# A change to a kernel

A Trainium2 kernel in Tile. Each change is traced through the code before it is run; then its result is given, and at the end why.

## The inputs

From the reference program:

~~~python
kernel_name = 'mk_conv_attn_hybrid_d4_conv_nhwc96_6cbbf9'
~~~

The reference program's inputs, by name, type and shape:

~~~text
x: float32 [4, 64, 64, 96]
L0_conv_W_in: float32 [384, 96]
L0_conv_conv_w: float32 [192, 192, 3, 3]
L0_conv_conv_b: float32 [192]
L0_conv_x_proj_w: float32 [38, 192]
L0_conv_dt_proj_w: float32 [192, 6]
L0_conv_dt_proj_b: float32 [192]
L0_conv_A_logs: float32 [192, 16]
L0_conv_Ds: float32 [192]
L0_conv_W_out: float32 [96, 192]
L1_conv_dw_kernel: float32 [3, 3, 1, 96]
L1_conv_dw_bias: float32 [96]
L1_conv_pw_kernel: float32 [1, 1, 96, 96]
L1_conv_pw_bias: float32 [96]
L1_conv_gamma: float32 [96]
L1_conv_beta: float32 [96]
L1_conv_moving_mean: float32 [96]
L1_conv_moving_var: float32 [96]
L2_attn_Wqkv: float32 [96, 288]
L2_attn_bqkv: float32 [288]
L2_attn_Wff: float32 [96, 96]
L2_attn_bff: float32 [96]
L2_ffn_W1: float32 [384, 96]
L2_ffn_b1: float32 [384]
L2_ffn_W2: float32 [96, 384]
L2_ffn_b2: float32 [96]
L3_attn_w1: float32 [192, 96]
L3_attn_bn1_gamma: float32 [192]
L3_attn_bn1_beta: float32 [192]
L3_attn_bn1_mean: float32 [192]
L3_attn_bn1_var: float32 [192]
L3_attn_r: float32 [192, 192]
L3_attn_i: float32 [192, 192]
L3_attn_rb: float32 [192]
L3_attn_ib: float32 [192]
L3_attn_w2: float32 [96, 192]
L3_attn_bn2_gamma: float32 [96]
L3_attn_bn2_beta: float32 [96]
L3_attn_bn2_mean: float32 [96]
L3_attn_bn2_var: float32 [96]
L3_ffn_W1: float32 [384, 96]
L3_ffn_b1: float32 [384]
L3_ffn_W2: float32 [96, 384]
L3_ffn_b2: float32 [96]
~~~

## The kernel

This version passes the check below. Parts that the changes do not touch are left out, as marked.

~~~python
from contextlib import ExitStack
from itertools import chain, islice
import numpy as np
import concourse.bass as bass
import concourse.tile as tile
from concourse import mybir
from concourse._compat import with_exitstack
F32 = mybir.dt.float32
F16 = mybir.dt.float16
F8 = mybir.dt.float8e5
AF = mybir.ActivationFunctionType
ALU = mybir.AluOpType
PSUM = bass.MemoryType.PSUM
DRAM = bass.MemoryType.DRAM
NB = 4
HW = 64
L = HW * HW
C = 96
DI = 192
NS = 16
NG = DI // 8
RK = 6
BLK = 512
NBLK = L // BLK
RPB = BLK // HW
HID = 384
N1 = 64
def conv_taps():
    return [(1, 1)] + [(y, x) for y in range(3) for x in range(3) if (y, x) != (1, 1)]
def tap_window(ky, kx, r0):
    dy, dx = ky - 1, kx - 1
    ra, rb = max(0, -dy - r0), min(RPB, HW - dy - r0)
    ca, cb = max(0, -dx), min(HW, HW - dx)
    return dy, dx, ra, rb, ca, cb
CH = 1024
NCH = L // CH
@with_exitstack
def layer0(ctx: ExitStack, tc: tile.TileContext, a: dict, x1):
    nc = tc.nc
    cp = ctx.enter_context(tc.tile_pool(name="a_const", bufs=1))
    big = ctx.enter_context(tc.tile_pool(name="a_big", bufs=1))
    wk = ctx.enter_context(tc.tile_pool(name="a_work", bufs=1))
    dr = ctx.enter_context(tc.tile_pool(name="a_dram", bufs=1, space=DRAM))
    ps = ctx.enter_context(tc.tile_pool(name="a_psum", bufs=1, space=PSUM))
    def const(name, shape, src):
        t = cp.tile(shape, F32, tag=name, name=name)
        nc.sync.dma_start(t, src)
        return t
    gavg = const("gavg", [C, C], a["gavg"])
    w_in = const("w_in", [C, 2 * DI], a["w_inT"])
    conv_w = const("conv_w", [C, 2, 9, DI], a["convT"])
    conv_b = const("conv_b", [C, 2], a["conv_b"])
    xproj = const("xproj", [C, 2, RK + 2 * NS], a["xprojT"])
    dt_w = const("dt_w", [RK, DI], a["dt_wT"])
    dt_b = const("dt_b", [C, 2], a["dt_b"])
    w_out = const("w_out", [C, 2, C], a["w_outT"])
    red = const("red", [128, 32], a["red"])
    d4 = const("d4", [C, 2], a["ds"])
    nega = const("nega", [128, NG], a["a_logs"])
    nc.vector.tensor_scalar(d4, d4, 4.0, None, ALU.mult)
    nc.scalar.activation(nega, nega, AF.Exp)
    one = cp.tile([C, 2], F32, tag="one", name="one")
    nc.vector.memset(one[:, 0:1], 1.0)
    nc.vector.memset(one[:, 1:2], -1.0)
    nc.vector.tensor_scalar(nega, nega, -1.0, None, ALU.mult)
    def dram(name, shape):
        return [dr.tile(shape, F32, tag=f"{name}{b}", name=f"{name}{b}") for b in range(NB)]
    delta_s = [dram("delta_s", [DI, L]), dram("deltaT_s", [DI, L])]
    du_s = [dram("du_s", [DI, L]), dram("duT_s", [DI, L])]
    bc_s = [dram("bc_s", [2 * NS, L]), dram("bcT_s", [2 * NS, L])]
    y_s = [dram("y_s", [DI, L]), dram("yT_s", [DI, L])]
    y2_s = dram("y2_s", [DI, L])
    ud_s = dram("ud_s", [DI, L])
    sz_s = dram("sz_s", [DI, L])
    def k2(name, shape=(C, BLK)):
        return wk.tile(list(shape), F32, tag="k2", name=name, bufs=8)
    def k10(name):
        return wk.tile([C, RPB + 2, HW], F32, tag="k10", name=name, bufs=2)
    def pre_psum(name, rows=C, cols=BLK):
        t = ps.tile([128, BLK], F32, tag="pre", name=name, bufs=3)
        return t[:rows, :cols]
    def turn(src, dst):
        n = src.shape[0]
        t = wk.tile([C, L], F32, tag="turn", name="turn")
        nc.sync.dma_start(t[:n, :], src)
        for q in range(NCH):
            o = wk.tile([C, CH], F32, tag="turned", name="turned")
            w = CH // HW
            nc.scalar.copy(
                o[:n, :].rearrange("p (w h) -> p w h", h=HW),
                t[:n, :].rearrange("p (h w) -> p w h", w=HW)[:, q * w : (q + 1) * w, :],
            )
            nc.sync.dma_start(dst[:, q * CH : (q + 1) * CH], o[:n, :])
    def natural_exp():
        tc.keep_in_program_order(nc.scalar.preload_act_table_set("natural_log_exp_and_others"))
    def pre(b):
        x = a["xT"][:, b * L : (b + 1) * L]
        stats = wk.tile([C, NBLK, 6], F32, tag="stats", name="stats")
        for i in range(NBLK):
            xs = k2("xs")
            nc.sync.dma_start(xs, x[:, i * BLK : (i + 1) * BLK])
            nc.vector.bn_stats(stats[:, i, :], xs)
        mv = wk.tile([C, 2], F32, tag="mv", name="mv")
        nc.vector.bn_aggr(mv, stats.rearrange("p a b -> p (a b)"))
        gn = wk.tile([C, 4], F32, tag="gn", name="gn", bufs=2)
        pm = pre_psum("pm", C, 1)
        nc.tensor.matmul(pm, lhsT=gavg, rhs=mv[:, 0:1], start=True, stop=True)
        nc.vector.tensor_copy(gn[:, 2:3], pm)
        nc.vector.tensor_tensor(gn[:, 3:4], mv[:, 0:1], gn[:, 2:3], ALU.subtract)
        nc.vector.tensor_tensor(gn[:, 3:4], gn[:, 3:4], gn[:, 3:4], ALU.mult)
        nc.vector.tensor_tensor(gn[:, 3:4], gn[:, 3:4], mv[:, 1:2], ALU.add)
        pv = pre_psum("pv", C, 1)
        nc.tensor.matmul(pv, lhsT=gavg, rhs=gn[:, 3:4], start=True, stop=True)
        nc.vector.tensor_scalar(gn[:, 3:4], pv, 1e-5, None, ALU.add)
        nc.scalar.activation(gn[:, 3:4], gn[:, 3:4], AF.Sqrt)
        nc.vector.reciprocal(gn[:, 0:1], gn[:, 3:4])
        nc.vector.tensor_tensor(gn[:, 1:2], gn[:, 2:3], gn[:, 0:1], ALU.mult)
        nc.vector.tensor_scalar(gn[:, 1:2], gn[:, 1:2], -1.0, None, ALU.mult)
        yield
        for i in range(NBLK):
            r0 = RPB * i
            lo, hi = max(r0 - 1, 0), min(r0 + RPB + 1, HW)
            n = hi - lo
            cols = slice(i * BLK, (i + 1) * BLK)
            xb = k10("xb")
            nc.sync.dma_start(
                xb[:, :n, :], x[:, lo * HW : hi * HW].rearrange("p (r w) -> p r w", w=HW)
            )
            nc.scalar.activation(
                xb[:, :n, :], xb[:, :n, :], AF.Identity, scale=gn[:, 0:1], bias=gn[:, 1:2]
            )
            xp = wk.tile([C, 2, RPB + 2, HW], F32, tag="xp", name="xp")
            for c in range(2):
                for ra, rb in ((0, 5), (5, n)):
                    p = pre_psum("p_xp", C, (rb - ra) * HW)
                    nc.tensor.matmul(
                        p, lhsT=w_in[:, c * C : (c + 1) * C], rhs=xb[:, ra:rb, :],
                        start=True, stop=True,
                    )
                    nc.scalar.copy(xp[:, c, ra:rb, :], p.rearrange("p (r w) -> p r w", w=HW))
            yield
            u = wk.tile([C, 2, BLK], F32, tag="u", name="u", bufs=2)
            for oc in range(2):
                p = pre_psum("p_conv").rearrange("p (r w) -> p r w", w=HW)
                todo = [(t, kc) for t in conv_taps() for kc in range(2)]
                for k, ((ky, kx), kc) in enumerate(todo):
                    dy, dx, ra, rb, ca, cb = tap_window(ky, kx, r0)
                    at = r0 + dy - lo
                    nc.tensor.matmul(
                        p[:, ra:rb, ca:cb],
                        lhsT=conv_w[:, kc, ky * 3 + kx, oc * C : (oc + 1) * C],
                        rhs=xp[:, kc, at + ra : at + rb, ca + dx : cb + dx],
                        start=(k == 0), stop=(k == len(todo) - 1),
                    )
                nc.scalar.activation(
                    u[:, oc, :], p.rearrange("p r w -> p (r w)"), AF.Silu,
                    bias=conv_b[:, oc : oc + 1],
                )
            for c in range(2):
                p = pre_psum("p_z")
                nc.tensor.matmul(
                    p, lhsT=w_in[:, DI + c * C : DI + (c + 1) * C],
                    rhs=xb[:, r0 - lo : r0 - lo + RPB, :], start=True, stop=True,
                )
                sz = k2("sz")
                nc.scalar.activation(sz, p, AF.Silu)
                nc.sync.dma_start(sz_s[b][c * C : (c + 1) * C, cols], sz)
            natural_exp()
            for c in range(2):
                ud = k2("ud")
                nc.scalar.mul(ud, u[:, c, :], d4[:, c : c + 1])
                nc.sync.dma_start(ud_s[b][c * C : (c + 1) * C, cols], ud)
            yield
            px = pre_psum("p_xd", RK + 2 * NS)
            for c in range(2):
                nc.tensor.matmul(
                    px, lhsT=xproj[:, c, :], rhs=u[:, c, :], start=(c == 0), stop=(c == 1)
                )
            xd = k2("xd", (RK + 2 * NS, BLK))
            nc.scalar.copy(xd, px)
            nc.sync.dma_start(bc_s[0][b][:, cols], xd[RK : RK + 2 * NS, :])
            for c in range(2):
                rows = slice(c * C, (c + 1) * C)
                p = pre_psum("p_dt")
                nc.tensor.matmul(p, lhsT=dt_w[:, rows], rhs=xd[:RK, :], start=True, stop=True)
                e = k2("e")
                r = k2("r")
                nc.scalar.activation(e, p, AF.Abs, bias=dt_b[:, c : c + 1])
                nc.scalar.activation(r, p, AF.Relu, bias=dt_b[:, c : c + 1])
                nc.scalar.activation(e, e, AF.Exp, scale=-1.0)
                w = k2("w")
                nc.scalar.activation(w, e, AF.Identity, bias=one[:, 0:1])
                lg = k2("lg")
                nc.scalar.activation(lg, w, AF.Ln)
                nc.scalar.activation(w, w, AF.Identity, bias=one[:, 1:2])
                nc.gpsimd.tensor_tensor(w, w, e, ALU.subtract)
                nc.gpsimd.tensor_tensor(r, r, lg, ALU.add)
                nc.gpsimd.tensor_tensor(r, r, w, ALU.subtract)
                nc.sync.dma_start(delta_s[0][b][rows, cols], r)
                du = k2("du")
                nc.gpsimd.tensor_tensor(du, r, u[:, c, :], ALU.mult)
                nc.sync.dma_start(du_s[0][b][rows, cols], du)
            yield
    def turns(b):
        turn(bc_s[0][b], bc_s[1][b])
        yield
        for c in range(2):
            rows = slice(c * C, (c + 1) * C)
            turn(delta_s[0][b][rows, :], delta_s[1][b][rows, :])
            yield
            turn(du_s[0][b][rows, :], du_s[1][b][rows, :])
            yield
    def turn_back(b):
        for c in range(2):
            rows = slice(c * C, (c + 1) * C)
            turn(y_s[1][b][rows, :], y2_s[b][rows, :])
            yield
    def post(b):
        for i in range(NBLK):
            cols = slice(i * BLK, (i + 1) * BLK)
            p = pre_psum("p_out")
            for c in range(2):
                rows = slice(c * C, (c + 1) * C)
                y, y2, u = k2("y_in"), k2("y2_in"), k2("u_in")
                nc.sync.dma_start(y, y_s[0][b][rows, cols])
                nc.sync.dma_start(y2, y2_s[b][rows, cols])
                nc.sync.dma_start(u, ud_s[b][rows, cols])
                nc.gpsimd.tensor_tensor(y, y, u, ALU.add)
                sz = k2("sz_in")
                nc.sync.dma_start(sz, sz_s[b][rows, cols])
                nc.gpsimd.tensor_tensor(y, y, y2, ALU.add)
                nc.gpsimd.tensor_tensor(y, y, sz, ALU.mult)
                nc.tensor.matmul(p, lhsT=w_out[:, c, :], rhs=y, start=(c == 0), stop=(c == 1))
            xr = k2("xr")
            nc.sync.dma_start(xr, a["xT"][:, b * L + i * BLK : b * L + (i + 1) * BLK])
            nc.vector.tensor_tensor(xr, p, xr, ALU.add)
            nc.scalar.activation(xr, xr, AF.Relu)
            nc.sync.dma_start(x1[b][:, cols], xr)
            yield
    def chunk(q):
        return slice(q * CH, (q + 1) * CH)
    def load(b, g, o):
        rows = slice(g * 8, (g + 1) * 8)
        dl, du = [], []
        for q in range(NCH):
            for dst, src, n, tag, bufs in ((dl, delta_s, "dl", "dl", 7), (du, du_s, "B", "B", 8)):
                t = big.tile([128, CH], F32, tag=tag, name=n, bufs=bufs)
                nc.sync.dma_start(
                    t, src[o][b][rows, chunk(q)].unsqueeze(0).broadcast_to([NS, 8, CH])
                )
                dst.append(t)
        return dl, du
    def inputs(du, rep):
        for q in range(NCH):
            nc.gpsimd.tensor_tensor(du[q], du[q], rep[q], ALU.mult)
    def decay(g, dl, q):
        pa = ps.tile([128, CH], F32, tag="pa", name="pa", bufs=2)
        nc.scalar.activation(pa, dl[q], AF.Exp, scale=nega[:, g : g + 1])
        return pa
    def scan(b, g, o, dl, B, rep, beside):
        rows = slice(g * 8, (g + 1) * 8)
        S = []
        for q in range(NCH):
            pa = decay(g, dl, q)
            s = big.tile([128, CH], F32, tag="S", name="S", bufs=6)
            nc.vector.tensor_tensor_scan(
                s, pa, B[q], S[-1][:, CH - 1 : CH] if S else 0.0, ALU.mult, ALU.add
            )
            S.append(s)
        beside()
        last = None
        for q in reversed(range(NCH)):
            if q < NCH - 1:
                pa = decay(g, dl, q)
            nc.vector.tensor_tensor_scan(
                B[q][:, ::-1], pa[:, ::-1], B[q][:, ::-1],
                last[:, 0:1] if last is not None else 0.0, ALU.mult, ALU.add,
            )
            last = B[q]
            nc.vector.tensor_tensor(S[q], S[q], B[q], ALU.add)
            nc.gpsimd.tensor_tensor(S[q], S[q], rep[q], ALU.mult)
            if q % 2 == 1:
                py = ps.tile([128, BLK], F32, tag="py", name="py")
            for k in range(2):
                at = 32 * (2 * (q % 2) + k)
                nc.tensor.matmul(
                    py[at : at + 32, :], lhsT=red, rhs=S[q][:, k * BLK : (k + 1) * BLK],
                    start=True, stop=True,
                )
            if q % 2 == 0:
                ys = wk.tile([128, BLK], F32, tag="ys", name="ys", bufs=2)
                nc.scalar.copy(ys, py)
                for j in range(4):
                    i = 2 * q + j
                    nc.sync.dma_start(
                        y_s[o][b][rows, i * BLK : (i + 1) * BLK], ys[32 * j : 32 * j + 8, :]
                    )
    def replicas(b, o):
        both = []
        for k in range(2):
            both.append([])
            for q in range(NCH):
                t = big.tile([128, CH], F32, tag=f"rep{k}", name=f"rep{k}", bufs=NCH)
                nc.sync.dma_start(
                    t, bc_s[o][b][k * NS : (k + 1) * NS, chunk(q)].unsqueeze(1).broadcast_to([NS, 8, CH])
                )
                both[k].append(t)
        return both
    halves = [(b, o) for b in range(NB) for o in ((0, 1) if b < NB - 1 else (1, 0))]
    phases = [(b, g, o) for b, o in halves for g in range(NG)]
    def beside_half(h):
        b, o = halves[h]
        first = h % 2 == 0
        steps = []
        if h == 0:
            steps.append((turns(0), 5))
        if first and b > 0:
            steps += [(turn_back(b - 1), 2), (post(b - 1), NBLK)]
        if first and b + 1 < NB:
            steps.append((before[b + 1], NBLK + 1 if b == 0 else 1))
        if not first and b + 1 < NB:
            steps.append((before[b + 1], 2 * NBLK if b == 0 else 3 * NBLK))
            steps.append((turns(b + 1), 5))
        if not first and b + 1 == NB:
            steps.append((turn_back(b), 2))
        return steps
    before = [pre(b) for b in range(NB)]
    for _ in before[0]:
        pass
    rep = replicas(*halves[0])
    loaded = load(*phases[0])
    inputs(loaded[1], rep[0])
    for n, (b, g, o) in enumerate(phases):
        if g == 0:
            steps = beside_half(n // NG)
            aside = chain(*(islice(s, k) for s, k in steps))
            n_aside = sum(k for _, k in steps)
            done = 0
        nxt = phases[n + 1] if n + 1 < len(phases) else None
        ahead = []
        def beside():
            nonlocal done
            if nxt is not None:
                ahead.append(replicas(nxt[0], nxt[2]) if g == NG - 1 else rep)
                ahead.append(load(*nxt))
                inputs(ahead[1][1], ahead[0][0])
            while done < min(n_aside, -(-n_aside * (g + 1) // (NG - 3))):
                next(aside)
                done += 1
        scan(b, g, o, *loaded, rep[1], beside)
        if ahead:
            rep, loaded = ahead
    for _ in post(NB - 1):
        pass
@with_exitstack
def layers123(ctx: ExitStack, tc: tile.TileContext, a: dict, x1, out):
    nc = tc.nc
    cp = ctx.enter_context(tc.tile_pool(name="b_const", bufs=1))
    big = ctx.enter_context(tc.tile_pool(name="b_big", bufs=2))
    setup = ExitStack()
    tmp = setup.enter_context(tc.tile_pool(name="b_setup", bufs=4))
    ps = ctx.enter_context(tc.tile_pool(name="b_psum", bufs=6, space=PSUM))
    def psum(name, rows=128, cols=BLK, tag="mm", bufs=6):
        return ps.tile([128, BLK], F32, tag=tag, name=name, bufs=bufs)[:rows, :cols]
    turn = [0]
    def evacuate(dst, src, relu=False):
        turn[0] ^= 1
        if turn[0]:
            nc.scalar.activation(dst, src, AF.Relu if relu else AF.Copy)
        elif relu:
            nc.vector.tensor_scalar(dst, src, 0.0, None, ALU.max)
        else:
            nc.vector.tensor_copy(dst, src)
    def const(name, shape, src):
        t = cp.tile(shape, F32, tag=name, name=name)
        nc.sync.dma_start(t, src)
        return t
    def scratch(name, shape):
        return tmp.tile(shape, F32, tag="w_tmp", name=name)
# ... lines 380 to 384 left out
    def rsqrt(t, eps):
        nc.vector.tensor_scalar(t, t, eps, None, ALU.add)
        nc.scalar.activation(t, t, AF.Sqrt)
        nc.vector.reciprocal(t, t)
# ... lines 389 to 391 left out
    taps = cp.tile([C, 9, C], F32, tag="taps", name="taps")
    for t in range(9):
        nc.vector.tensor_scalar(taps[:, t, :], pw, dw[:, t : t + 1], None, ALU.mult)
    l1s = cp.tile([C, 2], F32, tag="l1s", name="l1s")
# ... lines 396 to 410 left out
    def quantised(name, shape, src):
        t = scratch(name + "_f", shape)
        nc.sync.dma_start(t, src)
        q = cp.tile(shape, F8, tag=name, name=name)
        nc.vector.tensor_copy(q, t, saturate=False)
        return q
    def ffn_weights(n):
        w1 = quantised(f"w1_{n}", [C, HID], a[f"{n}_W1T"])
        w2 = quantised(f"w2_{n}", [128, 3, C], a[f"{n}_W2T"])
        biases = []
        for k, shape in (("b1", [128, 3]), ("b2", [C, 1])):
            q = quantised(f"{k}q_{n}", shape, a[f"{n}_{k}"])
            t = cp.tile(shape, F32, tag=f"{k}_{n}", name=f"{k}_{n}")
            nc.vector.tensor_copy(t, q)
            biases.append(t)
        return w1, w2, *biases
    ffn2 = ffn_weights("L2")
    ffn3 = ffn_weights("L3")
    w1s = cp.tile([C + 1, DI], F32, tag="w1s", name="w1s")
# ... lines 430 to 439 left out
    filt = cp.tile([128, DI], F32, tag="filt", name="filt")
    nc.sync.dma_start(filt[0:N1, :], a["rd"].broadcast_to([N1, DI]))
    nc.sync.dma_start(filt[N1:128, :], a["idg"].broadcast_to([N1, DI]))
    imp = cp.tile([128, DI], F32, tag="imp", name="imp")
# ... lines 444 to 450 left out
    s2 = cp.tile([C, 2], F32, tag="s2", name="s2")
# ... lines 452 to 457 left out
    wk = ctx.enter_context(tc.tile_pool(name="b_work", bufs=2))
    def blk(i):
        return slice(i * BLK, (i + 1) * BLK)
    def b16(name):
        return big.tile([128, L], F32, tag="b16", name=name, bufs=2)
# ... lines 463 to 479 left out
    def layernorm(t, dst):
        xc = dst if dst.dtype == F32 else b16("xc")[:C, :]
        for h in range(2):
            half = range(h * NBLK // 2, (h + 1) * NBLK // 2)
            pv = psum("p_var", 128, 16, tag="acc", bufs=2)
            for i in half:
# ... lines 486 to 488 left out
                sq = wk.tile([C, BLK], F32, tag="sq", name="sq")
# ... lines 490 to 496 left out
            rs = wk.tile([128, 16], F32, tag="rs", name="rs")
# ... lines 498 to 515 left out
    def attention(t):
# ... lines 517 to 519 left out
        for i in range(NBLK):
# ... lines 521 to 524 left out
            lt = wk.tile([128, 4, C + 1], F32, tag="lt", name="lt")
# ... lines 526 to 532 left out
        def small(name, rows, cols=C):
            return wk.tile([rows, cols], F32, tag="at", name=name, bufs=4)
        def product(name, rows, lhsT, rhs):
            p = psum("p_" + name, rows, C)
            nc.tensor.matmul(p, lhsT=lhsT, rhs=rhs, start=True, stop=True)
            return p
# ... lines 539 to 548 left out
        bias = wk.tile([C, 1], F32, tag="at_bias", name="at_bias")
# ... lines 550 to 558 left out
    def feed_forward(t, weights, done=None):
        w1, w2, b1, b2 = weights
        q = wk.tile([C, L], F8, tag="q8", name="q8", bufs=1)
        layernorm(t, q)
        for i in range(NBLK):
            y = wk.tile([128, 3, BLK], F16, tag="y16", name="y16")
# ... lines 565 to 572 left out
            h = wk.tile([128, 3, BLK], F8, tag="h8", name="h8")
# ... lines 574 to 579 left out
            z = wk.tile([C, BLK], F16, tag="z16", name="z16")
# ... lines 581 to 585 left out
    def spectral(t):
# ... lines 587 to 591 left out
        for hc in range(3):
            hs = slice(hc * N1, (hc + 1) * N1)
            hb = big.tile([128, N1, N1], F32, tag="hb", name="hb", bufs=2)
# ... lines 595 to 607 left out
            z = big.tile([128, N1, N1], F32, tag="z", name="z", bufs=3)
# ... lines 609 to 618 left out
        os_ = [
            big.tile([128, N1, C // 2], F32, tag="hb", name=f"o{k}", bufs=2) for k in range(2)
        ]
        for k0 in range(0, N1, 4):
            if k0 % 8 == 0:
                tw = wk.tile([128, 8, 128], F32, tag="tw", name="tw")
# ... lines 625 to 633 left out
            ya = wk.tile([128, 4, 128], F32, tag="ya", name="ya")
            yb = wk.tile([N1, 4, 128], F32, tag="yb", name="yb")
# ... lines 636 to 643 left out
        vs = [big.tile([128, N1 // 2, C], F32, tag="z", name=f"v{k}", bufs=3) for k in range(2)]
# ... lines 645 to 660 left out
        for n0 in range(0, N1, 8):
            tw = wk.tile([128, 8, N1], F32, tag="itw", name="itw")
# ... lines 663 to 670 left out
            o = wk.tile([C, 8, N1], F32, tag="o_bn", name="o_bn")
# ... lines 672 to 675 left out
    for b in range(NB):
        t = big.tile([C, L], F32, tag="t", name="t", bufs=2)
# ... lines 678 to 680 left out
        spectral(t)
        def store(i):
            nc.sync.dma_start(out[:, b * L + i * BLK : b * L + (i + 1) * BLK], t[:, blk(i)])
        feed_forward(t, ffn3, store)
def kernel_body(tc: tile.TileContext, a: dict, out):
    with tc.tile_pool(name="x1", bufs=1, space=DRAM) as dr:
        x1 = [dr.tile([C, L], F32, tag=f"x1_{b}", name=f"x1_{b}") for b in range(NB)]
        layer0(tc, a, x1)
        layers123(tc, a, x1, out)
def host_layout(i):
    f = lambda v: np.ascontiguousarray(v)
    cols = lambda v, n: f(v.reshape(n, -1).T)
# ... lines 693 to 741 left out
    turn = lambda k: np.exp(2j * np.pi * (k % L) / L)
    def pairs(m, axis):
        return f(
            np.concatenate(
                [np.concatenate([m.real, m.imag], axis), np.concatenate([-m.imag, m.real], axis)]
            ).astype(np.float32)
        )
# ... lines 749 to 756 left out
def kernel(**inputs):
# ... lines 758 to 761 left out
    for name, v in host_layout({k: np.asarray(v) for k, v in inputs.items()}).items():
        arrays[f"in_{name}"] = v
        args[name] = nc.dram_tensor(
            f"in_{name}", v.shape, mybir.dt.from_np(v.dtype), kind="ExternalInput"
        ).ap()
    out = nc.dram_tensor("out_0", (C, NB * L), F32, kind="ExternalOutput").ap()
# ... lines 768 to 772 left out
~~~

## The check

Each version is built for the chip and then run in the instruction-level simulator with its race detector on. The run must end, and the outputs must be finite and agree with the reference within bounds. A version can fail by a data race, a semaphore race, a deadlock, NaN or inf, wrong values, a read of memory that it has not written, or a refusal by the build. The simulator fills memory that was never written with NaN and refuses most reads of bytes that still belong to an earlier tile. Tile gives a tile its slot at its first write; tiles of one tag take their slots in the order in which the code first writes them, while other ready work may be reordered; a deadlock over slots is found when the kernel is built. The race detector takes semaphore waits and drains, with what follows from them, as order. Queue order serves between TensorE's matmuls and transposes, except in the row-tile case below; on another engine it does not order a compute instruction's write after an earlier compute instruction's read, whatever the distance. It also counts as data races, when nothing orders them, two engines on one PSUM bank and 32-partition quadrant, reads included; two matmuls from different row tiles of one tiling mode into one bank and quadrant; and two Pool instructions in which different Q7 cores both read or both write the same 16 partitions, the cores being counted from each operand's start partition. A wait on an engine's compute instruction covers its earlier compute instructions. Most reads of SBUF or PSUM bytes last written under another tensor's name are refused, padding included.

## Change 1, to the kernel above

~~~diff
--- before.py
+++ after.py
@@ -1,5 +1,4 @@
 from contextlib import ExitStack
-from itertools import chain, islice
 import numpy as np
 import concourse.bass as bass
 import concourse.tile as tile
@@ -73,283 +72,412 @@
     ud_s = dram("ud_s", [DI, L])
     sz_s = dram("sz_s", [DI, L])
     def k2(name, shape=(C, BLK)):
-        return wk.tile(list(shape), F32, tag="k2", name=name, bufs=8)
+        return wk.tile(list(shape), F32, tag="k2", name=name, bufs=11)
     def k10(name):
         return wk.tile([C, RPB + 2, HW], F32, tag="k10", name=name, bufs=2)
     def pre_psum(name, rows=C, cols=BLK):
         t = ps.tile([128, BLK], F32, tag="pre", name=name, bufs=3)
         return t[:rows, :cols]
+    ordered = [False]
+    def natural_exp():
+        ins = nc.scalar.preload_act_table_set("natural_log_exp_and_others")
+        if not ordered[0]:
+            tc.keep_in_program_order(ins)
     def turn(src, dst):
         n = src.shape[0]
+        yield "short"
         t = wk.tile([C, L], F32, tag="turn", name="turn")
         nc.sync.dma_start(t[:n, :], src)
         for q in range(NCH):
-            o = wk.tile([C, CH], F32, tag="turned", name="turned")
+            yield "short"
+            o = wk.tile([C, CH], F32, tag="turned", name="turned", bufs=2)
             w = CH // HW
             nc.scalar.copy(
                 o[:n, :].rearrange("p (w h) -> p w h", h=HW),
                 t[:n, :].rearrange("p (h w) -> p w h", w=HW)[:, q * w : (q + 1) * w, :],
             )
-            nc.sync.dma_start(dst[:, q * CH : (q + 1) * CH], o[:n, :])
-    def natural_exp():
-        tc.keep_in_program_order(nc.scalar.preload_act_table_set("natural_log_exp_and_others"))
+            nc.scalar.dma_start(dst[:, q * CH : (q + 1) * CH], o[:n, :])
     def pre(b):
         x = a["xT"][:, b * L : (b + 1) * L]
         stats = wk.tile([C, NBLK, 6], F32, tag="stats", name="stats")
-        for i in range(NBLK):
-            xs = k2("xs")
-            nc.sync.dma_start(xs, x[:, i * BLK : (i + 1) * BLK])
-            nc.vector.bn_stats(stats[:, i, :], xs)
+        for i in range(0, NBLK, 2):
+            yield "short"
+            for k in (i, i + 1):
+                xs = k2("xs")
+                nc.sync.dma_start(xs, x[:, k * BLK : (k + 1) * BLK])
+                nc.vector.bn_stats(stats[:, k, :], xs)
+        yield "short"
         mv = wk.tile([C, 2], F32, tag="mv", name="mv")
         nc.vector.bn_aggr(mv, stats.rearrange("p a b -> p (a b)"))
         gn = wk.tile([C, 4], F32, tag="gn", name="gn", bufs=2)
         pm = pre_psum("pm", C, 1)
         nc.tensor.matmul(pm, lhsT=gavg, rhs=mv[:, 0:1], start=True, stop=True)
+        yield "short"
         nc.vector.tensor_copy(gn[:, 2:3], pm)
         nc.vector.tensor_tensor(gn[:, 3:4], mv[:, 0:1], gn[:, 2:3], ALU.subtract)
         nc.vector.tensor_tensor(gn[:, 3:4], gn[:, 3:4], gn[:, 3:4], ALU.mult)
         nc.vector.tensor_tensor(gn[:, 3:4], gn[:, 3:4], mv[:, 1:2], ALU.add)
         pv = pre_psum("pv", C, 1)
         nc.tensor.matmul(pv, lhsT=gavg, rhs=gn[:, 3:4], start=True, stop=True)
+        yield "short"
         nc.vector.tensor_scalar(gn[:, 3:4], pv, 1e-5, None, ALU.add)
+        yield "long"
         nc.scalar.activation(gn[:, 3:4], gn[:, 3:4], AF.Sqrt)
+        natural_exp()
+        yield "short"
         nc.vector.reciprocal(gn[:, 0:1], gn[:, 3:4])
         nc.vector.tensor_tensor(gn[:, 1:2], gn[:, 2:3], gn[:, 0:1], ALU.mult)
         nc.vector.tensor_scalar(gn[:, 1:2], gn[:, 1:2], -1.0, None, ALU.mult)
-        yield
+        def rows_of(i):
+            r0 = RPB * i
+            return r0, max(r0 - 1, 0), min(r0 + RPB + 1, HW)
+        def load_x(i):
+            _, lo, hi = rows_of(i)
+            xb = k10("xb")
+            nc.sync.dma_start(
+                xb[:, : hi - lo, :], x[:, lo * HW : hi * HW].rearrange("p (r w) -> p r w", w=HW)
+            )
+            return xb
+        nxt = load_x(0)
+        late = []
         for i in range(NBLK):
-            r0 = RPB * i
-            lo, hi = max(r0 - 1, 0), min(r0 + RPB + 1, HW)
+            r0, lo, hi = rows_of(i)
             n = hi - lo
             cols = slice(i * BLK, (i + 1) * BLK)
-            xb = k10("xb")
-            nc.sync.dma_start(
-                xb[:, :n, :], x[:, lo * HW : hi * HW].rearrange("p (r w) -> p r w", w=HW)
-            )
+            def store(dst, src):
+                late.append((dst, src))
+            def flush():
+                for dst, src in late:
+                    nc.sync.dma_start(dst, src)
+                late.clear()
+            yield "short"
+            flush()
+            xb = nxt
             nc.scalar.activation(
                 xb[:, :n, :], xb[:, :n, :], AF.Identity, scale=gn[:, 0:1], bias=gn[:, 1:2]
             )
+            if i + 1 < NBLK:
+                nxt = load_x(i + 1)
             xp = wk.tile([C, 2, RPB + 2, HW], F32, tag="xp", name="xp")
-            for c in range(2):
-                for ra, rb in ((0, 5), (5, n)):
+            parts = ((0, 5), (5, n))
+            def project(c):
+                ps_ = []
+                for ra, rb in parts:
                     p = pre_psum("p_xp", C, (rb - ra) * HW)
                     nc.tensor.matmul(
                         p, lhsT=w_in[:, c * C : (c + 1) * C], rhs=xb[:, ra:rb, :],
                         start=True, stop=True,
                     )
+                    ps_.append(p)
+                return ps_
+            def projected(c, ps_):
+                for (ra, rb), p in zip(parts, ps_):
                     nc.scalar.copy(xp[:, c, ra:rb, :], p.rearrange("p (r w) -> p r w", w=HW))
-            yield
+            p0 = project(0)
+            yield "short"
+            projected(0, p0)
+            p1 = project(1)
+            yield "short"
+            projected(1, p1)
             u = wk.tile([C, 2, BLK], F32, tag="u", name="u", bufs=2)
-            for oc in range(2):
-                p = pre_psum("p_conv").rearrange("p (r w) -> p r w", w=HW)
+            def conv(oc):
+                p = pre_psum("p_conv")
+                pr = p.rearrange("p (r w) -> p r w", w=HW)
                 todo = [(t, kc) for t in conv_taps() for kc in range(2)]
                 for k, ((ky, kx), kc) in enumerate(todo):
                     dy, dx, ra, rb, ca, cb = tap_window(ky, kx, r0)
                     at = r0 + dy - lo
                     nc.tensor.matmul(
-                        p[:, ra:rb, ca:cb],
+                        pr[:, ra:rb, ca:cb],
                         lhsT=conv_w[:, kc, ky * 3 + kx, oc * C : (oc + 1) * C],
                         rhs=xp[:, kc, at + ra : at + rb, ca + dx : cb + dx],
                         start=(k == 0), stop=(k == len(todo) - 1),
                     )
-                nc.scalar.activation(
-                    u[:, oc, :], p.rearrange("p r w -> p (r w)"), AF.Silu,
-                    bias=conv_b[:, oc : oc + 1],
-                )
-            for c in range(2):
+                return p
+            def gate(c):
                 p = pre_psum("p_z")
                 nc.tensor.matmul(
                     p, lhsT=w_in[:, DI + c * C : DI + (c + 1) * C],
                     rhs=xb[:, r0 - lo : r0 - lo + RPB, :], start=True, stop=True,
                 )
+                return p
+            pc = [conv(0)]
+            yield "short"
+            pc.append(conv(1))
+            yield "short"
+            pz = [gate(0)]
+            yield "long"
+            nc.scalar.activation(u[:, 0, :], pc[0], AF.Silu, bias=conv_b[:, 0:1])
+            pz.append(gate(1))
+            nc.scalar.activation(u[:, 1, :], pc[1], AF.Silu, bias=conv_b[:, 1:2])
+            for c in range(2):
                 sz = k2("sz")
-                nc.scalar.activation(sz, p, AF.Silu)
-                nc.sync.dma_start(sz_s[b][c * C : (c + 1) * C, cols], sz)
+                nc.scalar.activation(sz, pz[c], AF.Silu)
+                nc.scalar.dma_start(sz_s[b][c * C : (c + 1) * C, cols], sz)
             natural_exp()
+            yield "short"
             for c in range(2):
                 ud = k2("ud")
                 nc.scalar.mul(ud, u[:, c, :], d4[:, c : c + 1])
-                nc.sync.dma_start(ud_s[b][c * C : (c + 1) * C, cols], ud)
-            yield
+                nc.scalar.dma_start(ud_s[b][c * C : (c + 1) * C, cols], ud)
             px = pre_psum("p_xd", RK + 2 * NS)
             for c in range(2):
                 nc.tensor.matmul(
                     px, lhsT=xproj[:, c, :], rhs=u[:, c, :], start=(c == 0), stop=(c == 1)
                 )
+            yield "short"
             xd = k2("xd", (RK + 2 * NS, BLK))
             nc.scalar.copy(xd, px)
-            nc.sync.dma_start(bc_s[0][b][:, cols], xd[RK : RK + 2 * NS, :])
-            for c in range(2):
-                rows = slice(c * C, (c + 1) * C)
+            nc.scalar.dma_start(bc_s[0][b][:, cols], xd[RK : RK + 2 * NS, :])
+            def step(c):
                 p = pre_psum("p_dt")
-                nc.tensor.matmul(p, lhsT=dt_w[:, rows], rhs=xd[:RK, :], start=True, stop=True)
-                e = k2("e")
-                r = k2("r")
+                nc.tensor.matmul(
+                    p, lhsT=dt_w[:, c * C : (c + 1) * C], rhs=xd[:RK, :], start=True, stop=True
+                )
+                return p
+            def exponentials(c, p):
+                e, r = k2("e"), k2("r")
                 nc.scalar.activation(e, p, AF.Abs, bias=dt_b[:, c : c + 1])
                 nc.scalar.activation(r, p, AF.Relu, bias=dt_b[:, c : c + 1])
                 nc.scalar.activation(e, e, AF.Exp, scale=-1.0)
-                w = k2("w")
+                return e, r
+            def logarithms(e):
+                w, lg = k2("w"), k2("lg")
                 nc.scalar.activation(w, e, AF.Identity, bias=one[:, 0:1])
-                lg = k2("lg")
                 nc.scalar.activation(lg, w, AF.Ln)
                 nc.scalar.activation(w, w, AF.Identity, bias=one[:, 1:2])
+                return w, lg
+            def sums(c, e, r, w, lg):
+                rows = slice(c * C, (c + 1) * C)
                 nc.gpsimd.tensor_tensor(w, w, e, ALU.subtract)
                 nc.gpsimd.tensor_tensor(r, r, lg, ALU.add)
+                yield "short"
                 nc.gpsimd.tensor_tensor(r, r, w, ALU.subtract)
-                nc.sync.dma_start(delta_s[0][b][rows, cols], r)
+                store(delta_s[0][b][rows, cols], r)
                 du = k2("du")
                 nc.gpsimd.tensor_tensor(du, r, u[:, c, :], ALU.mult)
-                nc.sync.dma_start(du_s[0][b][rows, cols], du)
-            yield
+                store(du_s[0][b][rows, cols], du)
+            pd = step(0)
+            yield "short"
+            e0, r0_ = exponentials(0, pd)
+            pd = step(1)
+            yield "short"
+            w0, lg0 = logarithms(e0)
+            yield "short"
+            e1, r1 = exponentials(1, pd)
+            for k in sums(0, e0, r0_, w0, lg0):
+                yield k
+                flush()
+                w1, lg1 = logarithms(e1)
+            yield "short"
+            flush()
+            for k in sums(1, e1, r1, w1, lg1):
+                yield k
+        yield "short"
+        flush()
     def turns(b):
-        turn(bc_s[0][b], bc_s[1][b])
-        yield
+        yield from turn(bc_s[0][b], bc_s[1][b])
         for c in range(2):
             rows = slice(c * C, (c + 1) * C)
-            turn(delta_s[0][b][rows, :], delta_s[1][b][rows, :])
-            yield
-            turn(du_s[0][b][rows, :], du_s[1][b][rows, :])
-            yield
+            yield from turn(delta_s[0][b][rows, :], delta_s[1][b][rows, :])
+            yield from turn(du_s[0][b][rows, :], du_s[1][b][rows, :])
     def turn_back(b):
         for c in range(2):
             rows = slice(c * C, (c + 1) * C)
-            turn(y_s[1][b][rows, :], y2_s[b][rows, :])
-            yield
+            yield from turn(y_s[1][b][rows, :], y2_s[b][rows, :])
     def post(b):
+        def load(i, c):
+            rows, cols = slice(c * C, (c + 1) * C), slice(i * BLK, (i + 1) * BLK)
+            ts = []
+            for name, src in (("y_in", y_s[0]), ("u_in", ud_s), ("y2_in", y2_s), ("sz_in", sz_s)):
+                t = k2(name)
+                nc.sync.dma_start(t, src[b][rows, cols])
+                ts.append(t)
+            return ts
+        yield "short"
+        held = load(0, 0)
         for i in range(NBLK):
             cols = slice(i * BLK, (i + 1) * BLK)
             p = pre_psum("p_out")
             for c in range(2):
-                rows = slice(c * C, (c + 1) * C)
-                y, y2, u = k2("y_in"), k2("y2_in"), k2("u_in")
-                nc.sync.dma_start(y, y_s[0][b][rows, cols])
-                nc.sync.dma_start(y2, y2_s[b][rows, cols])
-                nc.sync.dma_start(u, ud_s[b][rows, cols])
+                yield "short"
+                y, u, y2, sz = held
+                if (i, c) != (NBLK - 1, 1):
+                    held = load(i + c, 1 - c)
                 nc.gpsimd.tensor_tensor(y, y, u, ALU.add)
-                sz = k2("sz_in")
-                nc.sync.dma_start(sz, sz_s[b][rows, cols])
                 nc.gpsimd.tensor_tensor(y, y, y2, ALU.add)
+                yield "short"
                 nc.gpsimd.tensor_tensor(y, y, sz, ALU.mult)
                 nc.tensor.matmul(p, lhsT=w_out[:, c, :], rhs=y, start=(c == 0), stop=(c == 1))
             xr = k2("xr")
             nc.sync.dma_start(xr, a["xT"][:, b * L + i * BLK : b * L + (i + 1) * BLK])
+            yield "short"
             nc.vector.tensor_tensor(xr, p, xr, ALU.add)
             nc.scalar.activation(xr, xr, AF.Relu)
-            nc.sync.dma_start(x1[b][:, cols], xr)
-            yield
+            nc.scalar.dma_start(x1[b][:, cols], xr)
     def chunk(q):
         return slice(q * CH, (q + 1) * CH)
-    def load(b, g, o):
-        rows = slice(g * 8, (g + 1) * 8)
-        dl, du = [], []
-        for q in range(NCH):
-            for dst, src, n, tag, bufs in ((dl, delta_s, "dl", "dl", 7), (du, du_s, "B", "B", 8)):
-                t = big.tile([128, CH], F32, tag=tag, name=n, bufs=bufs)
-                nc.sync.dma_start(
-                    t, src[o][b][rows, chunk(q)].unsqueeze(0).broadcast_to([NS, 8, CH])
-                )
-                dst.append(t)
-        return dl, du
-    def inputs(du, rep):
-        for q in range(NCH):
-            nc.gpsimd.tensor_tensor(du[q], du[q], rep[q], ALU.mult)
-    def decay(g, dl, q):
-        pa = ps.tile([128, CH], F32, tag="pa", name="pa", bufs=2)
-        nc.scalar.activation(pa, dl[q], AF.Exp, scale=nega[:, g : g + 1])
-        return pa
-    def scan(b, g, o, dl, B, rep, beside):
-        rows = slice(g * 8, (g + 1) * 8)
-        S = []
-        for q in range(NCH):
-            pa = decay(g, dl, q)
-            s = big.tile([128, CH], F32, tag="S", name="S", bufs=6)
-            nc.vector.tensor_tensor_scan(
-                s, pa, B[q], S[-1][:, CH - 1 : CH] if S else 0.0, ALU.mult, ALU.add
-            )
-            S.append(s)
-        beside()
-        last = None
-        for q in reversed(range(NCH)):
-            if q < NCH - 1:
-                pa = decay(g, dl, q)
-            nc.vector.tensor_tensor_scan(
-                B[q][:, ::-1], pa[:, ::-1], B[q][:, ::-1],
-                last[:, 0:1] if last is not None else 0.0, ALU.mult, ALU.add,
-            )
-            last = B[q]
-            nc.vector.tensor_tensor(S[q], S[q], B[q], ALU.add)
-            nc.gpsimd.tensor_tensor(S[q], S[q], rep[q], ALU.mult)
-            if q % 2 == 1:
-                py = ps.tile([128, BLK], F32, tag="py", name="py")
-            for k in range(2):
-                at = 32 * (2 * (q % 2) + k)
-                nc.tensor.matmul(
-                    py[at : at + 32, :], lhsT=red, rhs=S[q][:, k * BLK : (k + 1) * BLK],
-                    start=True, stop=True,
-                )
-            if q % 2 == 0:
-                ys = wk.tile([128, BLK], F32, tag="ys", name="ys", bufs=2)
-                nc.scalar.copy(ys, py)
-                for j in range(4):
-                    i = 2 * q + j
-                    nc.sync.dma_start(
-                        y_s[o][b][rows, i * BLK : (i + 1) * BLK], ys[32 * j : 32 * j + 8, :]
-                    )
-    def replicas(b, o):
-        both = []
-        for k in range(2):
-            both.append([])
-            for q in range(NCH):
-                t = big.tile([128, CH], F32, tag=f"rep{k}", name=f"rep{k}", bufs=NCH)
-                nc.sync.dma_start(
-                    t, bc_s[o][b][k * NS : (k + 1) * NS, chunk(q)].unsqueeze(1).broadcast_to([NS, 8, CH])
-                )
-                both[k].append(t)
-        return both
     halves = [(b, o) for b in range(NB) for o in ((0, 1) if b < NB - 1 else (1, 0))]
     phases = [(b, g, o) for b, o in halves for g in range(NG)]
-    def beside_half(h):
+    N = len(phases)
+    dls, Bs, Ss, reps, pys = {}, {}, {}, {}, {}
+    def load_delta(n, q):
+        if n < N:
+            b, g, o = phases[n]
+            t = dls[n, q] = big.tile([128, CH], F32, tag="dl", name="dl", bufs=6)
+            nc.sync.dma_start(
+                t, delta_s[o][b][g * 8 : g * 8 + 8, chunk(q)].unsqueeze(0).broadcast_to([NS, 8, CH])
+            )
+    def load_du(n, q):
+        if n < N:
+            b, g, o = phases[n]
+            t = Bs[n, q] = big.tile([128, CH], F32, tag="B", name="B", bufs=8)
+            nc.sync.dma_start(
+                t, du_s[o][b][g * 8 : g * 8 + 8, chunk(q)].unsqueeze(0).broadcast_to([NS, 8, CH])
+            )
+    def load_rep(h, k, q):
+        if h < len(halves):
+            b, o = halves[h]
+            t = reps[h, k, q] = big.tile([128, CH], F32, tag=f"rep{k}", name=f"rep{k}", bufs=NCH)
+            nc.sync.dma_start(
+                t,
+                bc_s[o][b][k * NS : (k + 1) * NS, chunk(q)].unsqueeze(1).broadcast_to([NS, 8, CH]),
+            )
+    def times_b(n, q):
+        if n < N:
+            nc.gpsimd.tensor_tensor(Bs[n, q], Bs[n, q], reps[n // NG, 0, q], ALU.mult)
+    def times_c(n, q):
+        if n >= 0:
+            nc.gpsimd.tensor_tensor(Ss[n, q], Ss[n, q], reps[n // NG, 1, q], ALU.mult)
+    def decay(n, q):
+        if n < N:
+            pa = ps.tile([128, CH], F32, tag="pa", name="pa", bufs=2)
+            g = phases[n][1]
+            nc.scalar.activation(pa, dls[n, q], AF.Exp, scale=nega[:, g : g + 1])
+            return pa
+    def reduce(n, q):
+        if n < 0:
+            return
+        if q % 2 == 1:
+            pys[n, q // 2] = ps.tile([128, BLK], F32, tag="py", name="py")
+        py = pys[n, q // 2]
+        for k in range(2):
+            at = 32 * (2 * (q % 2) + k)
+            nc.tensor.matmul(
+                py[at : at + 32, :], lhsT=red, rhs=Ss[n, q][:, k * BLK : (k + 1) * BLK],
+                start=True, stop=True,
+            )
+    def result(n, half):
+        if n < 0:
+            return
+        b, g, o = phases[n]
+        ys = wk.tile([128, BLK], F32, tag="ys", name="ys", bufs=2)
+        nc.scalar.copy(ys, pys.pop((n, half)))
+        for j in range(4):
+            i = 4 * half + j
+            nc.scalar.dma_start(
+                y_s[o][b][g * 8 : g * 8 + 8, i * BLK : (i + 1) * BLK], ys[32 * j : 32 * j + 8, :]
+            )
+    aside = iter(())
+    waiting = [None]
+    def pieces(n, most, long):
+        for _ in range(most):
+            if waiting[0] is None:
+                waiting[0] = next(aside, None)
+            if waiting[0] is None or (waiting[0] == "long" and not long):
+                return
+            waiting[0] = next(aside, None)
+    def surroundings(h):
         b, o = halves[h]
-        first = h % 2 == 0
-        steps = []
-        if h == 0:
-            steps.append((turns(0), 5))
-        if first and b > 0:
-            steps += [(turn_back(b - 1), 2), (post(b - 1), NBLK)]
-        if first and b + 1 < NB:
-            steps.append((before[b + 1], NBLK + 1 if b == 0 else 1))
-        if not first and b + 1 < NB:
-            steps.append((before[b + 1], 2 * NBLK if b == 0 else 3 * NBLK))
-            steps.append((turns(b + 1), 5))
-        if not first and b + 1 == NB:
-            steps.append((turn_back(b), 2))
-        return steps
-    before = [pre(b) for b in range(NB)]
-    for _ in before[0]:
+        if h % 2 == 0:
+            if h == 0:
+                yield from turns(0)
+            if b > 0:
+                yield from turn_back(b - 1)
+                yield from post(b - 1)
+            if b + 1 < NB:
+                yield from pre(b + 1)
+                yield from turns(b + 1)
+        elif b + 1 == NB:
+            yield from turn_back(b)
+    for _ in pre(0):
         pass
-    rep = replicas(*halves[0])
-    loaded = load(*phases[0])
-    inputs(loaded[1], rep[0])
-    for n, (b, g, o) in enumerate(phases):
-        if g == 0:
-            steps = beside_half(n // NG)
-            aside = chain(*(islice(s, k) for s, k in steps))
-            n_aside = sum(k for _, k in steps)
-            done = 0
-        nxt = phases[n + 1] if n + 1 < len(phases) else None
-        ahead = []
-        def beside():
-            nonlocal done
-            if nxt is not None:
-                ahead.append(replicas(nxt[0], nxt[2]) if g == NG - 1 else rep)
-                ahead.append(load(*nxt))
-                inputs(ahead[1][1], ahead[0][0])
-            while done < min(n_aside, -(-n_aside * (g + 1) // (NG - 3))):
-                next(aside)
-                done += 1
-        scan(b, g, o, *loaded, rep[1], beside)
-        if ahead:
-            rep, loaded = ahead
+    for q in range(NCH):
+        load_rep(0, 0, q)
+        load_du(0, q)
+        load_delta(0, q)
+        times_b(0, q)
+    for q in range(NCH):
+        load_rep(0, 1, q)
+        load_du(1, q)
+    with tc.manual_schedule():
+        ordered[0] = True
+        pa = decay(0, 0)
+        last = {}
+        for n in range(N + 1):
+            h = n // NG
+            end = n == N
+            for q in range(NCH):
+                if q == 0:
+                    load_du(n + 1, 3) if n > 0 else None
+                if q < 2:
+                    load_delta(n + 1, q)
+                if n % NG == 0 and n > 0 and q > 0:
+                    load_rep(h, 1, q - 1)
+                later = decay(n, q + 1) if q < 3 else decay(n, 2)
+                if q == 0:
+                    times_c(n - 1, 0)
+                times_b(n + 1, q)
+                if q == 0:
+                    result(n - 1, 1)
+                if q < 2:
+                    reduce(n - 1, 1 - q)
+                if q == 2:
+                    result(n - 1, 0)
+                if end:
+                    continue
+                s = Ss[n, q] = big.tile([128, CH], F32, tag="S", name="S", bufs=6)
+                nc.vector.tensor_tensor_scan(
+                    s, pa, Bs[n, q], Ss[n, q - 1][:, CH - 1 : CH] if q else 0.0, ALU.mult, ALU.add
+                )
+                if q < 3:
+                    pa = later
+                last[0] = later
+            if end:
+                break
+            if n % NG == 0 and n > 0:
+                load_rep(h, 1, 3)
+            if n % NG == 1 or n == 0:
+                if n % NG == 1:
+                    aside = surroundings(h)
+            for k, q in enumerate(reversed(range(NCH))):
+                if k < 2:
+                    load_delta(n + 1, 2 + k)
+                if k > 0:
+                    load_du(n + 2, k - 1)
+                if n % NG == NG - 2:
+                    load_rep(h + 1, 0, k)
+                if k == 1:
+                    pa, later = later, decay(n, 1)
+                elif k == 2:
+                    pa, later = later, decay(n, 0)
+                elif k == 3:
+                    pa, later = later, decay(n + 1, 0)
+                R = Bs[n, q]
+                nc.vector.tensor_tensor_scan(
+                    R[:, ::-1], pa[:, ::-1], R[:, ::-1],
+                    Bs[n, q + 1][:, 0:1] if k else 0.0, ALU.mult, ALU.add,
+                )
+                nc.vector.tensor_tensor(Ss[n, q], Ss[n, q], R, ALU.add)
+                if k > 0:
+                    times_c(n, q + 1)
+                if k > 1:
+                    reduce(n, q + 2)
+                pieces(n, 2 if k == 0 else 1, k == 0)
+            pa = later
+        for _ in aside:
+            pass
+    ordered[0] = False
     for _ in post(NB - 1):
         pass
 @with_exitstack
~~~

### Trace

1. The diff, hunk by hunk.
 - Imports: `chain, islice` go; no printed line of the new version uses either.
 - `k2` goes from 8 to 11 slots of 2 KiB, and `turned` from 1 to 2 slots of 4 KiB.
 - `natural_exp` moves up and orders its load only while `ordered[0]` is false.
 - `turn`, `pre`, `turns`, `turn_back` and `post` become fine-grained generators yielding "short" or "long". Several stores move to `nc.scalar.dma_start`, and others are deferred through `late` and `flush`.
 - `load`, `scan` and `replicas` become per-chunk helpers over `dls, Bs, Ss, reps, pys`. `dl` goes from 7 to 6 slots.
 - The main loop runs under `tc.manual_schedule()`. Side work comes from `surroundings(h)` through `pieces`.

2. SBUF space. `dl` 24, `B` 32, `S` 24 and both `rep` 32 make 112 KiB. Work: `k2` 22, `xb` 5, `turn` 16, `turned` 8, `xp` 5, `u` 8, `ys` 4, together 68. Constants are about 18, mostly `conv_w` at 2*9*192*4 = 13.8 KB. The sum is near 198 to 200 KiB against about 208 usable, so it fits.

3. PSUM banks. `pa` takes two banks by two slots = 4, `pre` takes 3 and `py` takes 1, in all 8. With `pa`, at q=3 `decay(n,2)` needs the slot of the q=2 scan, which precedes it. At k=1 `decay(n,1)` needs the slot read by the k=0 scan, which also precedes it. With `py`, `result(n - 1, 1)` copies out before `reduce(n - 1, 1)` takes the next tile at q=0. With `pre`, `pc` holds two and `pz[0]` the third; `gate(1)` comes after the Silu that frees `pc[0]`. These close.

4. `dl` with 6 slots. Four are loaded first, then (1,0) and (1,1) at n=0, q=0 and 1. `load_delta(1,2)` at k=0 needs a free one: tile (0,3) had its only read, `decay(0,3)`, at q=2. At k=1, (0,2) was last read at q=3. In the next phase (2,0) can take (0,1), last read at k=1, and (2,1) can take (0,0), last read at k=2. From a free pool this turns over.

5. `B` with 8 slots. Prologue: phases 0 and 1 fill all 8. At n=0, k=1, `load_du(2,0)` is written before the k=1 scan, which still reads `Bs[n, q + 1][:, 0:1]` = B(0,3). Can this cycle? The load waits on the sync queue for that scan. The scan is on VectorE and needs `decay(0,2)` and B(0,2), both earlier. No printed dependence leads from it back to the load, so per-engine order gives a wait and not a cycle. How strictly `manual_schedule` orders slot grants is not visible, so this remains a small risk.

6. `S` with 6 slots. At n=1, q=2 the seventh tile needs one of phase 0. Chunks 3 and 2 were reduced at k=2 and k=3 of n=0, chunks 1 and 0 at q=0 and q=1 of n=1. Free slots exist. `rep1` at n%24==0, q=1 follows `times_c(n - 1, 0)` at q=0. `rep0` at n%24==22 follows `times_b(n + 1, q)` in the forward loop. Both close.

7. Does the side work finish before its data is read? Each trip of the loop in `pieces` advances the generator by one yield, after a free first `next`. Calls per phase: `pieces(n, 2 if k == 0 else 1, k == 0)`, so 2+1+1+1 = 5 at most, fewer if a "long" waits.
 Work for h=0: `turns(0)` is 5 turns of 1+4 yields = 25. `pre(1)` opens with 4+1+1+1+1+1 = 9. Each block yields: the flush, after `project(0)`, after `project(1)`, after `conv(0)`, after `conv(1)`, the long one, after `natural_exp`, after `px`, after `step(0)`, after `step(1)`, after `logarithms(e0)`, one in the first `sums`, one after it, one in the second `sums`; that is 14. Eight blocks give 112, and the final flush 1, so `pre(1)` has 122. `turns(1)` adds 25. Total: 172.

8. Capacity. `aside = surroundings(h)` is set when `n % NG == 1`: at n=1 for h=0 and next at n=25 for h=1. Phases 1 to 24 offer at most 24*5 = 120 pieces, short of 172.
 Is the rest kept? At n=25 the name is rebound without draining. `surroundings(1)` has b=0, h odd and `b + 1 == NB` false, so it yields nothing. `for _ in aside: pass` stands at the indentation of `for n in range(N + 1)`, so it runs once, after all phases, on the last generator only. The unfinished generator is dropped.

9. What is lost. After 25 pieces for `turns(0)`, at most 95 remain for `pre(1)`: 9 for the opening and 86 for blocks. Six whole blocks take 84, so blocks 6 and 7 cannot finish their delta and du stores. `turns(1)` never starts, so `bcT_s1`, `deltaT_s1` and `duT_s1` have no writer at all.

10. Who reads them? At n=46 (46 % 24 = 22), `load_rep(2, 0, k)` reads `bc_s[0][1]`; at k=3 it reads chunk 3, columns 3072 to 4095, which are blocks 6 and 7. Block 6's `bc_s` store comes after its eighth yield, beyond the two pieces left. `load_du(48, k - 1)` is issued in the same phase, and chunk 3 of `du_s[0][1]` follows at n=47. These DRAM columns were never written. At n=70, `load_rep(3, ...)` reads `bcT_s1`, which nothing writes.

11. Does half 0 itself hold? `turns(0)` needs 25 pieces and is done by about n=5, well before n=22 reads `bc_s[1][0]`. So the first bad read belongs to image 1. For h=2 the load grows: 10 + 41 + 122 + 25 = 198 against 120, so images 2 and 3 suffer the same loss.

12. Deferred stores: `flush` runs at the next yield and at the end of a complete `pre`. The tiles held in `late` are few against 11 slots. `post` holds 4+4+1 = 9. These close.

13. Weighing. The dropped generator is certain on every schedule, since it is decided by Python while tracing. It is met as a read of DRAM bytes that nothing wrote; NaN in the outputs would be its consequence. A build that stops on a tile with no writer, or on the slot wait of step 5, is the lesser alternative. The forecast is a read of unwritten memory.

Verdict before the run: it reads memory that it has not written, or goes out of bounds (chance of passing: 4 in 100).

### Result

The version produced NaN or inf.

~~~text
NonfiniteError: bc_s1_120 has 65536 nan elements, 50%
~~~

## Trying a fix

Step 8 found it. `bc_s1_120` fits image 1; 65536 of 131072 is half of a `[NS, 8, CH]` read. With waits for "long", five blocks store, so chunk 2 lacks block 5. The rebind at n=25 must spare the unfinished generator; h=1 offers no replacement work.

~~~diff
--- before.py
+++ after.py
@@ -449,5 +449,5 @@
                 load_rep(h, 1, 3)
             if n % NG == 1 or n == 0:
-                if n % NG == 1:
+                if n % NG == 1 and (h % 2 == 0 or h == len(halves) - 1):
                     aside = surroundings(h)
             for k, q in enumerate(reversed(range(NCH))):
~~~

Each even half's generator now has 240 calls before the next rebind. With waits at "long", h=0 needs about 185, h=2 and h=4 about 210. Image 3 ends near n=138, before its first read at n=142. Half 6 needs 51 of 120, so half 7 may rebind. The risk is that blocks, turns and `post`, now traced beside scans for the first time, expose a slot deadlock or race; the slot counts of `k2` appear to close. Chance of passing: 76 in 100.

The patched version passed the check.

The run confirms that the generator kept past n=25 removes the NaN; the separate counts of 185 and 210 rest on the code, and nothing was run on a chip. The patch cures the fault and gives up no overlap. The forecast's "traced beside scans for the first time" is false: `turns(0)`, five blocks and `post(0)` already were. The forecast's "Each even half's generator now has 240 calls" holds for halves 0, 2 and 4; half 6 has 120, as its later sentence says. The rebinds at n=49, 97, 145 and 169 are still unguarded and are safe by count alone.

## Why change 1 failed

The rule comes from the code: DRAM must be written before it is read. A Python generator that is dropped half-run never traces its remaining stores. Before the change the list `before` held each `pre(b)` across halves, and each half's `islice` counts were drained by `n_aside` before the next half began. A chip would compute on whatever the unwritten bytes hold, so it is harmed too.

The trace in hindsight. Step 8 decided it: the rebinding at n=25 drops an unfinished generator.

Step 9's "Six whole blocks take 84, so blocks 6 and 7 cannot finish" holds only as a bound that leaves the stalls out. The waits for "long" cost 11 of the 120 calls, so 109 pieces run: five whole blocks, with block 5 parked before its long piece. Step 10 therefore errs in "beyond the two pieces left" and names only chunk 3, "3072 to 4095", which is bad as well; chunk 2, at k=2, comes first.

Step 13's alternative of a build stop is settled: the version built and ran. Its forecast names the right fault but not the report: the bytes that nothing wrote showed as NaN in `bc_s1`, and the run stopped there. The missing `bcT_s1` writer and the loss for images 2 and 3 are real by the code, though the run stopped before them; the patched version gives those generators their 240 calls and has neither. Step 5's slot doubt rested on unseen scheduler behaviour; the build accepted it.

To carry over. When side work is moved into finer generator pieces, count the pieces against the calls per phase, stalls included, and check that rebinding the generator's name cannot drop an unfinished one whose stores a later phase reads.
